# A change to a kernel

A Trainium2 kernel in Tile. Each change is traced through the code before it is run; then its result is given, and at the end why.

## The inputs

From the reference program:

~~~python
kernel_name = 'mk_perceiver_d2_seqx_r4_8e91da'
~~~

The reference program's inputs, by name, type and shape:

~~~text
x: float32 [32, 64, 256]
ctx_1024: float32 [32, 1601, 256]
mask_BxS2_ik0: int32 [32, 1601]
L0_xattn_wq: float32 [256, 256]
L0_xattn_bq: float32 [256]
L0_xattn_wk: float32 [256, 256]
L0_xattn_bk: float32 [256]
L0_xattn_wv: float32 [256, 256]
L0_xattn_bv: float32 [256]
L0_xattn_wo: float32 [256, 256]
L0_xattn_bo: float32 [256]
L0_attn_basis_q: float32 [32, 256]
L0_attn_phase_q: float32 [256, 32]
L0_attn_amp_q: float32 [256, 32]
L0_attn_basis_k: float32 [32, 256]
L0_attn_phase_k: float32 [256, 32]
L0_attn_amp_k: float32 [256, 32]
L0_attn_basis_v: float32 [32, 256]
L0_attn_phase_v: float32 [256, 32]
L0_attn_amp_v: float32 [256, 32]
L0_attn_basis_o: float32 [32, 256]
L0_attn_phase_o: float32 [256, 32]
L0_attn_amp_o: float32 [256, 32]
L0_ffn_Wg: float32 [256, 1]
L0_ffn_Wq: float32 [256, 256]
L0_ffn_Wk: float32 [256, 256]
L0_ffn_Wv: float32 [256, 256]
L0_ffn_Wo: float32 [256, 256]
L1_xattn_q_w: float32 [256, 256]
L1_xattn_q_b: float32 [256]
L1_xattn_k_w: float32 [256, 256]
L1_xattn_k_b: float32 [256]
L1_xattn_v_w: float32 [256, 256]
L1_xattn_v_b: float32 [256]
L1_attn_ln_gamma: float32 [256]
L1_attn_ln_beta: float32 [256]
L1_attn_w_qkv: float32 [256, 3072]
L1_attn_w_out: float32 [1024, 256]
L1_attn_log_temp: float32 [1]
L1_ffn_Wq: float32 [256, 512]
L1_ffn_bq: float32 [512]
L1_ffn_bn_gamma: float32 [64]
L1_ffn_bn_beta: float32 [64]
L1_ffn_sub_key0: float32 [32, 32]
L1_ffn_sub_key1: float32 [32, 32]
L1_ffn_expert_down: float32 [256, 256]
L1_ffn_expert_up: float32 [256, 256]
~~~

## The kernel

This version passes the check below. Parts that the changes do not touch are left out, as marked.

~~~python
import math
from contextlib import ExitStack
import concourse.bass as bass
import concourse.tile as tile
from concourse import bass_isa, mybir
from concourse._compat import with_exitstack
from concourse.masks import make_identity
F32 = mybir.dt.float32
F32R = mybir.dt.float32r
BF16 = mybir.dt.bfloat16
I32 = mybir.dt.int32
AF = mybir.ActivationFunctionType
ALU = mybir.AluOpType
AX = mybir.AxisListType
PSUM = bass.MemoryType.PSUM
DRAM = bass.MemoryType.DRAM
P = 128
NB, NQ, D = 32, 64, 256
NT = NB * NQ // P
NTOK = NB * NQ
NG = NB // 4
NK = 1601
NCH = (NK + P - 1) // P
NKP = NCH * P
# ... lines 25 to 34 left out
def drain(steps):
# ... lines 36 to 40 left out
class Kernel:
    def __init__(self, ctx, tc, ins, out):
# ... lines 43 to 45 left out
        self.const = ctx.enter_context(tc.tile_pool(name="const", bufs=1))
        self.X = self.const.tile([P, NT, D], F32, tag="X", name="X")
        self.ident = self.const.tile([P, P], F32, tag="ident", name="ident")
# ... lines 49 to 53 left out
        self.sc = ctx.enter_context(tc.tile_pool(name="sa1_sc", bufs=1))
        keep = ctx.enter_context(tc.tile_pool(name="keep", bufs=1, space=DRAM))
# ... lines 56 to 58 left out
        self.mh = self.const.tile([P, NT], F32, tag="mh", name="mh")
# ... lines 60 to 184 left out
    def biases(self, wp, n, which):
        b = self.WNAMES[n][3]
        got = []
        for x in which:
# ... lines 189 to 191 left out
            else:
                got.append(self.load_cols(wp, full, 2, f"b{x}{n}"))
        return got
    def stream_setup(self, wp, bg, bank):
        nc, ins = self.nc, self.ins
        self.wo = self.load_weight(wp, "L0_xattn_wo")
        self.bo = self.load_row(wp, ins["L0_xattn_bo"], D, "bo0")
        for n, x in ((0, "v"), (1, "q"), (1, "k"), (1, "v")):
            dict(q=self.bq, k=self.bk, v=self.bv)[x].extend(self.biases(wp, n, x))
        yield
        self.wT = wp.tile([P, D], F32, tag="wT", name="wT")
        self.woT = wp.tile([NH, D], F32, tag="woT", name="woT")
        self.basT = wp.tile([P, 2, P], F32, tag="basT", name="basT")
        ph = bg.tile([P, 2, 4 * NH], F32, tag="kz", name="ph")
        am = bg.tile([P, 2, 4 * NH], F32, tag="pT", name="am")
        bas = bg.tile([P, D], F32, tag="kT", name="bas")
        for i, x in enumerate("qkvo"):
            sl = slice(i * NH, (i + 1) * NH)
            self.load_natural(ph[:, :, sl], ins[f"L0_attn_phase_{x}"])
            self.load_natural(am[:, :, sl], ins[f"L0_attn_amp_{x}"])
            nc.sync.dma_start(bas[sl], ins[f"L0_attn_basis_{x}"])
# ... lines 213 to 222 stand in the diff
            nc.gpsimd.memset(self.blk[h, h], 1.0)
        self.blkb = wp.tile([P, P], BF16, tag="blkb", name="blkb")
        nc.vector.tensor_copy(self.blkb, self.blk)
        yield
        self.eye = wp.tile([P, NQ], F32, tag="eye", name="eye")
        nc.vector.tensor_tensor(self.eye, self.ident[:, :64], self.ident[:, 64:], ALU.add)
# ... lines 229 to 234 left out
        self.tri = wp.tile([P, NQ], F32, tag="tri", name="tri64")
        for h in (slice(0, 64), slice(64, P)):
            nc.vector.tensor_copy(self.tri[h], tri[h, h])
        yield
        self.v2 = wp.tile([P, 4, 8, 32], F32, tag="v2", name="v2")
        nc.gpsimd.memset(self.v2, 0.0)
        nc.gpsimd.memset(self.v2[:, :, :, 16:17], 1.0)
# ... lines 242 to 246 left out
        tp = bank("set_wt")
# ... lines 248 to 251 left out
        tp = bank("set_wo")
# ... lines 253 to 259 left out
        tp = bank("set_bt")
# ... lines 261 to 266 left out
        for c0 in (0, half):
            n = min(half, NK - c0)
            mi = bg.tile([NB, half], I32, tag="kz", name=f"mi{c0}")
# ... lines 270 to 272 left out
            mf = bg.tile([NB, half], BF16, tag="pT", name=f"mf{c0}")
# ... lines 274 to 276 left out
    def temperature(self):
        nc, sc = self.nc, self.sc
# ... lines 279 to 282 left out
        temp = yield from self.exact_exp(sc, lt, "sa1_ex")
# ... lines 284 to 293 left out
        self.temp = temp
# ... lines 295 to 309 left out
            t = bg.tile([P, D], F32, tag="sp", name=f"sa1_{x}_t")
# ... lines 311 to 315 left out
    def weight_pieces(self, which):
        if which == "L1_attn_w_qkv":
            return [
                (self.ins[which][i * P : (i + 1) * P, c : c + 256], self.wid[i, :, c : c + 256])
                for i in range(2) for c in range(0, 3 * INNER, 256)
            ]
        return [
            (
                self.ins[which][i * P : (i + 1) * P, :], self.wod[:, i, :]
# ... lines 325 to 327 left out
    def weight_max(self, bg, which, got):
        nc = self.nc
        for i, (src, _) in enumerate(self.weight_pieces(which)):
            shape = [P] + list(src.shape)[1:]
            w = bg.tile(shape, F32, tag="sp", name=f"{which}_a{i}")
            nc.sync.dma_start(w, src)
            for _ in range(4):
                yield
            nc.vector.tensor_reduce(
                got[:, i : i + 1], w, AX.X, ALU.max,
# ... lines 338 to 347 stand in the diff
        nc = self.nc
        for i, (src, dst) in enumerate(self.weight_pieces(which)):
            shape = [P] + list(src.shape)[1:]
            w = bg.tile(shape, F32, tag="sp", name=f"{which}_b{i}")
# ... lines 352 to 354 left out
            r = bg.tile(shape, BF16, tag="spr", name=f"{which}_r{i}")
            nc.gpsimd.tensor_scalar(w, w, self.wscale[which][1], MAGIC, ALU.mult, ALU.add)
            yield
            yield
            nc.vector.tensor_scalar(r, w, MAGIC, 127.0, ALU.subtract, ALU.min)
# ... lines 360 to 363 left out
    def twice_normed(self, small, bg, t):
        nc = self.nc
        h = bg.tile([P, D], F32, tag="sp", name=f"sa1_h{t}")
        for i, src in enumerate((self.X[:, t, :], h)):
# ... lines 368 to 388 left out
    def stream(self):
        nc, tc, ins = self.nc, self.tc, self.ins
        with ExitStack() as ctx:
            def pool(tag, bufs=1, **kw):
                return ctx.enter_context(tc.tile_pool(name=f"st_{tag}", bufs=bufs, **kw))
            wp = pool("wp")
# ... lines 395 to 400 left out
            small = pool("s", 4)
            work = pool("w", 2)
# ... lines 403 to 419 left out
            def bank(name):
                banks[0] += 1
                banks[1] ^= 1
                return ps_m.tile([P, 512], F32, tag=f"mm{banks[1]}", name=name)
# ... lines 424 to 523 left out
            def finish(n, t):
                name = f"xa{n}_{t}"
                raw = bg.tile([P, 8, NQ], F32, tag="fraw", name=f"{name}_raw")
                nc.scalar.copy(raw, acc)
                yield
                yield
                o = yield from heads_out(raw, name, "f")
                nc.vector.tensor_tensor(o, o, self.bv[n], ALU.add)
                x = self.X[:, t, :]
# ... lines 533 to 536 left out
                oT = yield from flipped(o, name, "f")
                ao = bank(f"{name}_ao")
# ... lines 539 to 541 left out
                    )
                nc.vector.tensor_tensor(o, ao[:, :D], self.bo, ALU.add)
# ... lines 544 to 609 stand in the diff
                    yield
                    o = yield from heads_out(raw, f"{name}_{g}_{t}")
                    oT = yield from flipped(o, f"{name}_{g}_{t}")
                    yield from out(t, oT)
            def values(g, name, xT, w, cols):
                vp = bank(f"{name}_v{g}").rearrange("p (b n) -> p b n", n=P)
# ... lines 616 to 625 left out
                nc.scalar.copy(
                    self.v2[:, :, :, :16], vp.rearrange("p b (a d) -> p b a d", d=16)
                )
            def self0(g):
# ... lines 630 to 645 left out
                qT = bg.tile([P, 2, 2 * P], F32, tag="qf", name=f"sa0_qT{g}")
# ... lines 647 to 654 left out
                kT = bg.tile([P, 2, 2 * P], F32, tag="kT", name=f"sa0_kT{g}")
# ... lines 656 to 675 left out
            def ffn0(g):
# ... lines 677 to 684 left out
                def two(tag):
                    return small.tile([P, 2], F32, tag=f"ff_{tag}", name=f"ff0_{tag}{g}")
# ... lines 687 to 709 left out
                own, rank = two("own"), two("rank")
# ... lines 711 to 728 left out
                mask = wide("mask", BF16)
# ... lines 730 to 735 left out
                qT = bg.tile([P, 2, 2 * P], F32, tag="qf", name=f"ff0_qT{g}")
# ... lines 737 to 739 left out
                kT = bg.tile([P, 2, 2 * P], F32, tag="kT", name=f"ff0_kT{g}")
# ... lines 741 to 758 left out
            seq = []
# ... lines 760 to 770 left out
            def load(i, raw=None):
                if raw is None:
                    raw = inp.tile([P, 2, KG], F32, tag="raw", name=f"raw{i}", bufs=3)
                for b, k0, n, o in spans(i):
                    nc.sync.dma_start(
                        raw[:, :, o : o + n],
                        ins["ctx_1024"][b % NB, :, k0 : k0 + n].rearrange(
                            "(c p) n -> p c n", p=P
                        ),
                    )
                return raw
            def split(i):
                raw, n = raws.pop(i), 2 * width(i)
                hi = inp.tile([P, 2, KG], F32R, tag="chi", name=f"chi{i}", bufs=3)
                lo = inp.tile([P, 2, KG], F32R, tag="clo", name=f"clo{i}", bufs=3)
                nc.scalar.copy(hi[:, :, :n], raw[:, :, :n])
                (nc.vector if i < 2 else nc.gpsimd).tensor_tensor(
# ... lines 788 to 794 stand in the diff
                    for r in range(3 if g < 5 else 2)
                ]
                for g in range((NCH + 1) // 2)
            ]
            for ring in vring:
# ... lines 800 to 828 stand in the diff
                        ks[:, :, :, o : o + n],
                    )
            def weight(n, x):
                p, tag, k = (inp, "raw", 3) if n else (bg, ("kz", "pT")[x - 1], 1)
                raw = p.tile([P, 2, D], F32, tag=tag, name=f"wraw{n}_{x}", bufs=k)
                self.load_natural(raw, ins[self.WNAMES[n][x]])
                return raw
# ... lines 836 to 841 stand in the diff
                turn = len(seq) // 2
                def keys(i):
                    m = 2 * width(i)
                    hi, lo = parts[i]
                    n = layer(seq[i][0][0])
                    for b, _ in seq[i]:
                        if b not in kds:
                            kds[b] = dkv.tile([3, D, NKP], BF16, tag="kd", name=f"kd{b}")
                        keyed[b] = keyed.get(b, 0) + 1
                    r = work.tile([P, 2, KG], F32, tag="kr", name=f"kr{i}")
                    kp = bank(f"kp{i}").rearrange("p (c n) -> p c n", c=2)
# ... lines 853 to 861 left out
                    for oc in range(2):
                        nc.vector.tensor_scalar(
                            r[:, oc, :m], kp[:, oc, :m], self.bk[n][:, oc : oc + 1], None,
# ... lines 865 to 872 stand in the diff
                    w_ = width(i)
                    (b, c), (b1, _) = seq[i]
                    ring = vring[c // 2]
                    v = ring[(b if b == b1 else b // 2) % len(ring)]
                    for j, (b, c) in enumerate(seq[i]):
                        vs[b, c] = v[:, j]
                    vp = bank(f"vp{i}").rearrange("p (i d) -> p i d", i=2)
                    for i1 in range(2):
                        o = slice(i1 * w_, (i1 + 1) * w_)
# ... lines 882 to 889 left out
                    nc.scalar.copy(
                        v[:w_, :, :, :16], vp[:w_].rearrange("p c (h d) -> p c h d", d=16)
                    )
                    return 12 * D
# ... lines 894 to 917 stand in the diff
                        fetched(i + 3)
                        fetched(i + 4)
# ... lines 920 to 923 left out
            mms = [wp.tile([P, 2, 3], BF16, tag=f"mm{r}", name=f"mm_{r}") for r in range(4)]
            for mm in mms:
                nc.gpsimd.memset(mm[:, :, 0:1], 1.0)
            def fetch(u):
                b, q4 = divmod(u, 4)
                while keyed.get(b, 0) < NCH:
                    made[0] += next(proj)
                tick(b)
                first, NA = (1, 98) if layer(b) == 0 else (0, 99)
                k = kp_.tile([P, 4, NKE], BF16, tag="kst", name=f"kst{u}")
                for s, part in enumerate(PARTS):
                    nc.sync.dma_start(
                        k[s : 96 : 6],
                        kds[b][part, 64 * q4 : 64 * q4 + 64, :NKE].rearrange("(h d) n -> d h n", d=16),
# ... lines 938 to 943 left out
            def tokens(u):
                b, q4 = divmod(u, 4)
                return qsts[b // 4], 4 * q4, slice((b % 4) * NQ, (b % 4 + 1) * NQ)
            def maxima(u):
# ... lines 948 to 950 left out
                mx = small.tile([P, 2, 4], F32, tag="mx", name=f"mx{u}")
                mm = mms[u % 4]
                for p in range(2):
                    for g, (k0, n) in enumerate(NATGROUPS):
                        sp = ps_n.tile([P, 512], F32, tag="sp", name=f"sp{u}_{p}_{g}")
# ... lines 956 to 969 left out
                rp = ps_t.tile([P, 512], F32, tag="tp", name=f"rp{u}")
# ... lines 971 to 980 left out
            def probabilities(u, i):
# ... lines 982 to 984 left out
                two = min(2, NCH - 2 * i)
                m = min(P, NK - 2 * i * P)
                sp = ps_t.tile([P, 2, 4, NQ], F32, tag="tp", name=f"tp{u}_{i}")
# ... lines 988 to 997 left out
            def weighted(u, i, e):
                b, q4 = divmod(u, 4)
                slot = 2 * q4 + b % 2
                for c in range(2 * i, min(2 * i + 2, NCH)):
                    m = min(P, NK - c * P)
                    for h in range(4):
                        nc.tensor.matmul(
                            acc[32 * h : 32 * h + 17, slot, :], vs[b, c][:m, 4 * q4 + h, :],
                            e[:m, c - 2 * i, h, :], start=(c == 0), stop=(c == NCH - 1),
                        )
            NU = 2 * NB * 4
            proj = projections()
            made = [0]
            def keys_values(target, slack=0.0):
                while made[0] < target * PER_BATCH and (
                    banks[0] < 2 or made[0] < (target - slack) * PER_BATCH
                ):
                    got = next(proj, None)
                    if got is None:
                        return
                    made[0] += got
            ends, spare, groups, current = [], [], [], []
            def prepare():
# ... lines 1021 to 1027 stand in the diff
                for queue in (ends, spare):
                    while queue:
                        n, t, steps = queue[0]
                        if next(steps, True) is None:
                            return
                        queue.pop(0)
                        if n == 1:
                            spare.append((2, t, self.twice_normed(small, bg, t)))
                        elif n == 0 and t % 2 == 1:
                            g = t // 2
                            groups.append((128 + 16 * g - 2, self0(g)))
                            groups.append((128 + 16 * g - 1, ffn0(g)))
            def group_step():
                while current or groups:
                    if not current:
                        groups.sort(key=lambda x: x[0])
                        current.append(groups.pop(0)[1])
                    if next(current[0], True) is None:
                        return
                    current.pop()
            raws = {0: load(0)}
# ... lines 1049 to 1068 left out
            steps = queries(0, 0)
# ... lines 1070 to 1093 left out
            for u in range(NU):
                b, q4 = divmod(u, 4)
                if u in (2, 3, 4):
                    self.load_x(1 << (u - 1), 1 << (u - 1))
                if u in (8, 132):
                    spare.append((2, 0, prepare() if u == 8 else self.affine_grids(bg)))
                if u % 16 == 1 and u + 15 < NU:
                    groups.append((u + 15, queries(*divmod((u + 15) // 16, NG))))
                if u + 2 < NU and u + 2 not in ksts:
                    fetch(u + 2)
                nat = maxima(u + 1) if u + 1 < NU else iter(())
                for i in range(4):
                    for _ in range((3, 3, 3, 0)[i]):
                        next(nat, None)
                    for done in late:
                        weighted(*done)
                        if done[1] == 6 and done[0] % 8 == 7:
                            n, t = divmod(done[0] // 8, NT)
                            ends.append((n, t, finish(n, t)))
# ... lines 1113 to 1124 stand in the diff
                    pass
            for done in late:
                weighted(*done)
            ends.append((1, NT - 1, finish(1, NT - 1)))
# ... lines 1129 to 1140 stand in the diff
        m2 = pool.tile([P, 1], F32, tag="gr_m", name=f"{name}_m")
        f = pool.tile([P, 1], F32, tag="gr_f", name=f"{name}_f")
        c = pool.tile([P, 1], F32, tag="gr_c", name=f"{name}_c")
        s = pool.tile([P, 1], F32, tag=f"{name}_s", name=f"{name}_s")
        inv = pool.tile([P, 1], F32, tag=f"{name}_i", name=f"{name}_i")
        nc.vector.tensor_scalar(m2, m, 1e-8, None, ALU.max)
# ... lines 1147 to 1157 stand in the diff
        return drain(self.grid_steps(pool, m, name))
    def times(self, pool, a, b, name):
        t = pool.tile([P, 1], F32, tag=name, name=name)
        self.nc.vector.tensor_tensor(t, a, b, ALU.mult)
        return t
# ... lines 1163 to 1167 left out
    def exact_exp(self, pool, x, name):
# ... lines 1169 to 1175 left out
        nc.vector.tensor_scalar(n, n, MAGIC, None, ALU.subtract)
# ... lines 1177 to 1188 left out
    def l1_self(self, one, qk):
        nc, tc, sc = self.nc, self.tc, self.sc
        temp = self.temp
        with ExitStack() as ctx:
            keep = ctx.enter_context(tc.tile_pool(name="sa1_keep", bufs=1))
            small = ctx.enter_context(tc.tile_pool(name="sa1_small", bufs=2))
            psum = ctx.enter_context(tc.tile_pool(name="sa1_ps", bufs=1, space=PSUM))
            wout = keep.tile([P, 8, D], BF16, tag="wout", name="sa1_wout")
            v2 = keep.tile([P, NB, 512], BF16, tag="v2", name="sa1_v2")
# ... lines 1198 to 1207 left out
            def two(name, tags=(0, 1, 2, 3)):
# ... lines 1209 to 1211 left out
            def whole(name, shape, dt=F32):
                return fl.tile(shape, dt, tag=name.split("@")[0], name=f"sa1_{name}")
# ... lines 1214 to 1216 left out
            for i in range(2):
                nc.sync.dma_start(wi[:, i, :], self.wid[i])
            nc.sync.dma_start(h[:, 15:, :], self.hd[:, 15:, :])
# ... lines 1220 to 1226 stand in the diff
                r = whole(f"hr@{g}", [P, 4, D], BF16)
                b = whole(f"hb@{g}", [P, 4, D], BF16)
                nc.scalar.activation(y, h[:, 4 * g : 4 * g + 4, :], AF.Identity, scale=i_h)
                nc.vector.tensor_scalar(r, y, MAGIC, MAGIC, ALU.add, ALU.subtract)
                nc.vector.tensor_tensor(b, y, r, ALU.is_lt)
                tp = two(f"sa1_ht{g}").rearrange("p (c i n) -> p c i n", c=2, n=P)
                for cc in range(2):
                    for i in range(4):
                        x = slice(cc * P, (cc + 1) * P)
# ... lines 1236 to 1242 left out
                nc.scalar.copy(dst[:, 0], tp[:, 0])
# ... lines 1244 to 1246 left out
            def qkv(n, name):
# ... lines 1248 to 1273 left out
                return t, v2[:, 2 * b2 : 2 * b2 + 2, :]
            mx = sc.tile([P, 48], F32, tag="mxq", name="sa1_mxq")
            steps = self.pk_setup(one, two)
            for n in range(48):
                t, _ = qkv(n, "sa1_m")
                nc.vector.tensor_reduce(
                    mx[:, n : n + 1], t, AX.XY, ALU.max, apply_absolute_value=True
                )
                if n % 2:
                    next(steps, None)
# ... lines 1284 to 1290 stand in the diff
            def scaled(n, x, k, c, share):
                t = whole(f"fi@s{n}", list(x.shape))
                if n % share == share - 1:
# ... lines 1294 to 1297 left out
            def floored(t, dst):
                nc.vector.tensor_scalar(dst, t, MAGIC, MAGIC, ALU.add, ALU.subtract)
# ... lines 1300 to 1311 left out
            def dots(t, name, tags=(0, 1, 2, 3)):
                d = two(name, tags).rearrange("p (j a k) -> p j a k", j=2, k=NQ)
                for p in range(8):
                    for b2 in range(2):
                        n = slice(b2 * NQ, (b2 + 1) * NQ)
                        for j in range(2):
                            r = slice(64 * j, 64 * j + 64)
# ... lines 1319 to 1323 left out
            mx = sc.tile([P, NT], F32, tag="mxd", name="sa1_mxd")
            for t in range(NT):
                d = dots(t, f"sa1_dm{t}")
# ... lines 1327 to 1333 stand in the diff
            k2 = self.times(sc, self.times(sc, sq, i_d, "sa1_k2a"), temp, "sa1_k2")
            rows = rz.rearrange("p t j a -> p t (j a)")
            held = {0: dots(0, "sa1_dq0", (0, 1))}
            for t in range(NT + 2):
                if t + 1 < NT:
                    held[t + 1] = dots(t + 1, f"sa1_dq{t + 1}", (0, 1))
                if t < NT:
# ... lines 1341 to 1344 left out
                    top = small.tile([P, 16], F32, tag="top", name=f"sa1_top{t}")
                    tr = small.tile([P, 16], F32, tag="tr", name=f"sa1_topr{t}")
                    tb = small.tile([P, 16], F32, tag="tb", name=f"sa1_topb{t}")
                    tn = small.tile([P, 16], BF16, tag="tn", name=f"sa1_topn{t}")
                    nc.scalar.activation(y, d, AF.Identity, scale=k2)
                    nc.vector.tensor_reduce(top, d, AX.X, ALU.max)
                    nc.vector.tensor_scalar(r, y, MAGIC, MAGIC, ALU.add, ALU.subtract)
                    nc.vector.tensor_scalar(top, top, k2, None, ALU.mult)
                    nc.vector.tensor_tensor(b, y, r, ALU.is_lt)
# ... lines 1354 to 1360 left out
                if 1 <= t <= NT:
                    r, b, tn = held[t - 1]
                    u = two(f"sa1_u{t - 1}", (2, 3)).rearrange("p (j a k) -> p j a k", j=2, k=NQ)
                    for j in range(2):
                        a = slice(8 * j, 8 * j + 8)
                        nc.tensor.matmul(u[:, j], self.identb, r[:, a], start=True, stop=False)
                        nc.tensor.matmul(u[:, j], negb, b[:, a], start=False, stop=False)
                        nc.tensor.matmul(
                            u[:, j], self.identb,
                            tn[:, a].unsqueeze(2).to_broadcast([P, 8, NQ]),
# ... lines 1371 to 1373 left out
                    nc.scalar.activation(et, u.rearrange("p j a k -> p (j a) k"), AF.Exp, scale=s_d)
                    half = whole(f"half@{t}", [P, 16, NQ // 2])
                    part = whole(f"part@{t}", [P, 16, NQ // 4])
# ... lines 1377 to 1379 left out
                    nc.gpsimd.tensor_tensor(
                        part, half[:, :, : NQ // 4], half[:, :, NQ // 4 :], ALU.add
                    )
# ... lines 1383 to 1389 stand in the diff
                if t < NT:
                    et = e(t).rearrange("p (a k) -> p a k", k=NQ)
# ... lines 1392 to 1397 left out
                    nc.gpsimd.tensor_tensor(
                        x_, et, rows[:, t].unsqueeze(2).to_broadcast([P, 16, NQ]), ALU.mult
                    )
                    nc.vector.tensor_scalar(rf, xf, MAGIC, MAGIC, ALU.add, ALU.subtract)
                    nc.vector.tensor_tensor(bf, xf, rf, ALU.is_lt)
                    held[t] = r, b
                if 1 <= t <= NT:
                    r, b = held[t - 1]
                    tp = two(f"sa1_tp{t - 1}", (0, 1)).rearrange(
# ... lines 1407 to 1420 left out
                if t >= 2:
                    aT = held.pop(t - 2)
                    ox = two(f"sa1_ox{t - 2}", (2, 3)).rearrange(
                        "p (x m n) -> p x m n", x=2, n=P
                    )
                    for mm in range(4):
                        for b2 in range(2):
                            for j in range(2):
                                for x in range(2):
                                    r_ = slice(64 * x, 64 * x + 64)
                                    n = mm * P + j * 64
                                    nc.tensor.matmul(
                                        ox[64 * j : 64 * j + 64, x, mm, 64 * b2 : 64 * b2 + 64],
                                        v2[r_, 2 * (t - 2) + b2, n : n + 64],
# ... lines 1435 to 1438 left out
                    nc.vector.tensor_reduce(
                        mx[:, t - 2 : t - 1], ox, AX.X, ALU.max, apply_absolute_value=True
# ... lines 1441 to 1447 stand in the diff
            mf = sc.tile([P, NT // 4], F32, tag="mxf", name="sa1_mxf")
            fps = []
            last = None
            for t in range(NT + 1):
# ... lines 1452 to 1459 left out
                if last:
                    n, dst = t - 1, last[1]
                    floored(last[0], dst.rearrange("p c n -> p (c n)"))
                    if n % 4 == 0:
                        fps.append(two(f"sa1_fp{n}").rearrange("p (t d) -> p t d", d=D))
# ... lines 1465 to 1469 left out
                    if n % 4 == 3:
                        nc.vector.tensor_reduce(
                            mf[:, n // 4 : n // 4 + 1], fps[-1], AX.XY, ALU.max,
                            apply_absolute_value=True,
# ... lines 1474 to 1480 stand in the diff
            for g in range(4):
                y = whole(f"{'y' if g < 3 else 'fi'}@f{g}", [P, 4, D])
                for i in (slice(0, 2), slice(2, 4)) if g == 0 else (slice(0, 4),):
                    nc.scalar.activation(y[:, i], fps[g][:, i], AF.Identity, scale=k4)
                ys.append(y)
            def add(t, n):
# ... lines 1487 to 1489 left out
                nc.vector.tensor_scalar(r, y, MAGIC, MAGIC, ALU.add, ALU.subtract)
                nc.vector.tensor_tensor(b, y, r, ALU.is_lt)
                nc.vector.tensor_tensor(r, r, b, ALU.subtract)
                x = self.X[:, t : t + n, :]
                nc.vector.scalar_tensor_tensor(x, r, s_f, x, ALU.mult, ALU.add)
            return self.pk_front(ctx, qk, add, two)
# ... lines 1496 to 1498 left out
    def pk_setup(self, one, psum):
        nc, ins, NKEY = self.nc, self.ins, self.NKEY
        def tile(name, shape):
            return one.tile(shape, F32, tag=name, name=f"pk_{name}")
# ... lines 1503 to 1545 left out
        tp = psum("pk_kt")
# ... lines 1547 to 1549 left out
        tp = psum("pk_dt")
# ... lines 1551 to 1565 left out
    def pk_front(self, ctx, qk, add, two):
        nc, tc = self.nc, self.tc
        small = ctx.enter_context(tc.tile_pool(name="pk_fs", bufs=2))
        work = ctx.enter_context(tc.tile_pool(name="pk_fw", bufs=2))
        flat = qk.rearrange("p t s a n -> p (t s a n)").bitcast(F32)
        hT = flat[:, : 2 * NTOK].rearrange("p (c n) -> p c n", c=2)
        qT = flat[:, 2 * NTOK : 6 * NTOK].rearrange("p (c n) -> p c n", c=4)
# ... lines 1573 to 1656 left out
        def one(name):
            return small.tile([P, 1], F32, tag=name, name=f"pk_{name}")
# ... lines 1659 to 1683 left out
    def l1_ffn(self, hT, qT, G):
        nc, tc = self.nc, self.tc
        NE, NKEY, PAD, SENT, HIT = self.NE, self.NKEY, self.PAD, self.SENT, self.HIT
        with ExitStack() as ctx:
            big = ctx.enter_context(tc.tile_pool(name="pk_big", bufs=1))
            small = ctx.enter_context(tc.tile_pool(name="pk_small", bufs=2))
            work = ctx.enter_context(tc.tile_pool(name="pk_w", bufs=2))
# ... lines 1691 to 1696 left out
            def bank(name, tag):
                return psum.tile([P, 512], F32, tag=tag, name=name, bufs=1 + (tag in "bce"))
# ... lines 1699 to 1730 left out
            def scores(t):
                sp = bank(f"pk_sp{t}", "b")
# ... lines 1733 to 1832 left out
            raws, nps, ws, prs, wps, aTs, ops = {}, {}, {}, {}, {}, {}, {}
# ... lines 1834 to 1896 left out
    def run(self):
        self.stream()
        with self.tc.tile_pool(name="pk_one", bufs=1) as one, self.tc.manual_schedule():
# ... lines 1900 to 1926 left out
~~~

## The check

Each version is built for the chip and then run in the instruction-level simulator with its race detector on. The run must end, and the outputs must be finite and agree with the reference within bounds. A version can fail by a data race, a semaphore race, a deadlock, NaN or inf, wrong values, a read of memory that it has not written, or a refusal by the build. The simulator fills memory that was never written with NaN and refuses most reads of bytes that still belong to an earlier tile. Tile gives a tile its slot at its first write; tiles of one tag take their slots in the order in which the code first writes them, while other ready work may be reordered; a deadlock over slots is found when the kernel is built. The race detector takes semaphore waits and drains, with what follows from them, as order. Queue order serves between TensorE's matmuls and transposes, except in the row-tile case below; on another engine it does not order a compute instruction's write after an earlier compute instruction's read, whatever the distance. It also counts as data races, when nothing orders them, two engines on one PSUM bank and 32-partition quadrant, reads included; two matmuls from different row tiles of one tiling mode into one bank and quadrant; and two Pool instructions in which different Q7 cores both read or both write the same 16 partitions, the cores being counted from each operand's start partition. A wait on an engine's compute instruction covers its earlier compute instructions. Most reads of SBUF or PSUM bytes last written under another tensor's name are refused, padding included.

## Change 1, to the kernel above

~~~diff
--- before.py
+++ after.py
@@ -213,10 +213,12 @@
             yield
         self.wff = [self.load_weight(wp, f"L0_ffn_W{x}") for x in "qkvo"]
         self.wg = self.load_cols(wp, ins["L0_ffn_Wg"].rearrange("n o -> (n o)"), 2, "wg")
-        self.own = wp.tile([P, 8], F32, tag="own", name="own")
+        self.own = wp.tile([P, 4], F32, tag="own", name="own")
+        own8 = bg.tile([P, 8], F32, tag="o", name="own8")
         nc.vector.tensor_reduce(
-            self.own, self.ident.rearrange("p (h d) -> p h d", d=16), AX.X, ALU.add
+            own8, self.ident.rearrange("p (h d) -> p h d", d=16), AX.X, ALU.add
         )
+        nc.vector.tensor_tensor(self.own, own8[:, :4], own8[:, 4:], ALU.add)
         self.blk = wp.tile([P, P], F32, tag="blk", name="blk")
         nc.gpsimd.memset(self.blk, 0.0)
         for h in (slice(0, 64), slice(64, P)):
@@ -338,10 +340,9 @@
                 apply_absolute_value=True,
             )
         yield
-    def weight_grid(self, which, got):
-        m = self.all_max(self.sc, got, f"{which}_am")
-        for _ in range(6):
-            yield
+    def weight_grid(self, which, got, bank):
+        m = self.all_max(self.sc, got, f"{which}_am", bank)
+        yield
         self.wscale[which] = yield from self.grid_steps(self.sc, m, f"{which}_g")
         yield
     def weight_round(self, bg, which):
@@ -544,66 +545,74 @@
                 nc.vector.tensor_tensor(x, x, o, ALU.add)
                 yield
             def attention(g, name, qT, kT, mask, out):
-                def own_keys(t, c):
-                    kz = bg.tile([P, 2, 8, NQ], F32, tag="kz", name=f"{name}_kz{g}_{t}_{c}")
-                    for b in range(2):
-                        nc.gpsimd.tensor_tensor(
-                            kz[:, b],
-                            kT[:, c, (2 * t + b) * NQ : (2 * t + b + 1) * NQ]
-                            .unsqueeze(1).to_broadcast([P, 8, NQ]),
-                            self.own.unsqueeze(2).to_broadcast([P, 8, NQ]), ALU.mult,
-                        )
+                def own_keys(t):
+                    kz = bg.tile([P, 2, 2, 4, NQ], F32, tag="kz", name=f"{name}_kz{g}_{t}")
+                    for c in range(2):
+                        for b in range(2):
+                            n = 2 * t + b
+                            nc.gpsimd.tensor_tensor(
+                                kz[:, c, b],
+                                kT[:, c, n * NQ : (n + 1) * NQ]
+                                .unsqueeze(1).to_broadcast([P, 4, NQ]),
+                                self.own.unsqueeze(2).to_broadcast([P, 4, NQ]), ALU.mult,
+                            )
                         yield
                     return kz
                 for t in range(2):
                     e = bg.tile([P, 2, 8, NQ], F32, tag="e", name=f"{name}_e{g}_{t}")
-                    kz = yield from own_keys(t, 0)
-                    for c in range(2):
-                        sp = bank(f"{name}_s{g}_{t}_{c}").rearrange("p (h k) -> p h k", k=NQ)
+                    kz = yield from own_keys(t)
+                    yield
+                    for s in range(2):
+                        sp = bank(f"{name}_s{g}_{t}_{s}").rearrange(
+                            "p (c h k) -> p c h k", c=2, k=NQ
+                        )
                         if mask is not None:
                             nc.tensor.matmul(
-                                sp, self.blkb,
+                                sp.rearrange("p c h k -> p (c h) k"), self.blkb,
                                 mask[:, t, :].unsqueeze(1).to_broadcast([P, 8, NQ]),
                                 start=True, stop=False,
                             )
-                        for b in range(2):
-                            n = 2 * t + b
-                            nc.tensor.matmul(
-                                sp[64 * b : 64 * b + 64], qT[:, c, n * NQ : (n + 1) * NQ],
-                                kz[:, b].rearrange("p h k -> p (h k)"),
-                                start=mask is None, stop=True,
-                            )
-                        mx = small.tile([P, 8], F32, tag="mx8", name=f"{name}_mx{g}_{t}_{c}")
+                        for c in range(2):
+                            for b in range(2):
+                                n = 2 * t + b
+                                r = slice(64 * (s ^ b), 64 * (s ^ b) + 64)
+                                nc.tensor.matmul(
+                                    sp[64 * b : 64 * b + 64, c].rearrange("p h k -> p (h k)"),
+                                    qT[r, c, n * NQ : (n + 1) * NQ],
+                                    kz[r, c, b].rearrange("p h k -> p (h k)"),
+                                    start=mask is None, stop=True,
+                                )
+                        sp = sp.rearrange("p c h k -> p (c h) k")
+                        mx = small.tile([P, 8], F32, tag="mx8", name=f"{name}_mx{g}_{t}_{s}")
                         nc.vector.tensor_reduce(mx, sp, AX.X, ALU.max)
                         nc.vector.tensor_tensor(
-                            e[:, c], sp, mx.unsqueeze(2).to_broadcast([P, 8, NQ]), ALU.subtract
+                            e[:, s], sp, mx.unsqueeze(2).to_broadcast([P, 8, NQ]), ALU.subtract
                         )
                         yield
-                        nc.scalar.activation(e[:, c], e[:, c], AF.Exp)
-                        if c == 0:
-                            kz = yield from own_keys(t, 1)
+                        nc.scalar.activation(e[:, s], e[:, s], AF.Exp)
                     yield
                     pT = bg.tile([P, 8, P], F32, tag="pT", name=f"{name}_pT{g}_{t}")
-                    for c in range(2):
-                        tp = bank(f"{name}_tp{g}_{t}_{c}").rearrange("p (a n) -> p a n", n=P)
+                    for s in range(2):
+                        tp = bank(f"{name}_tp{g}_{t}_{s}").rearrange("p (a n) -> p a n", n=P)
                         for pp in range(4):
                             nc.tensor.transpose(
                                 tp[:, pp, :],
-                                e[:, c, 2 * pp : 2 * pp + 2, :].rearrange("p j k -> p (j k)"),
+                                e[:, s, 2 * pp : 2 * pp + 2, :].rearrange("p j k -> p (j k)"),
                                 self.ident,
                             )
-                        nc.scalar.copy(pT[:, 4 * c : 4 * c + 4, :], tp)
+                        nc.scalar.copy(pT[:, 4 * s : 4 * s + 4, :], tp)
                         yield
                     av = bank(f"{name}_av{g}_{t}").rearrange("p (s q) -> p s q", q=NQ)
                     for b in range(2):
                         for q4 in range(4):
                             for hh in range(4):
-                                p, j = (4 * q4 + hh) // 2, hh % 2
+                                j = hh % 2
                                 r = slice(64 * j, 64 * j + 64)
+                                pp = 4 * (q4 % 2 ^ b) + 2 * (q4 // 2) + hh // 2
                                 nc.tensor.matmul(
                                     av[32 * hh : 32 * hh + 32, 2 * q4 + b, :],
-                                    self.v2[r, 2 * t + b, p, :],
-                                    pT[r, p, 64 * b : 64 * b + 64], start=True, stop=True,
+                                    self.v2[r, 2 * t + b, (4 * q4 + hh) // 2, :],
+                                    pT[r, pp, 64 * b : 64 * b + 64], start=True, stop=True,
                                 )
                     raw = bg.tile([P, 8, NQ], F32, tag="kz", name=f"{name}_raw{g}_{t}")
                     nc.scalar.copy(raw, av)
@@ -788,7 +797,7 @@
                     lo[:, :, :n], raw[:, :, :n], hi[:, :, :n].bitcast(F32), ALU.subtract
                 )
                 return hi, lo
-            kds, vs, ksts, cuts, wanted = {}, {}, {}, [], []
+            kds, vs, ksts, cuts, loads = {}, {}, {}, [], []
             vring = [
                 [
                     vp_.tile([P, 2, 16, 17], F32, tag=f"v{g}_{r}", name=f"v{g}_{r}")
@@ -800,29 +809,36 @@
                 for v in ring:
                     nc.gpsimd.memset(v[:, :, :, 16:17], 1.0)
             def tick(b=-1):
+                while b < 0 and loads:
+                    loads.pop(0)()
+                left = 2
                 for one in list(cuts):
-                    while next(one[1], True) is None:
-                        if one[0] > b:
+                    work = one[1] != "store"
+                    if one[0] > b and work:
+                        if left == 0:
+                            continue
+                        left -= 1
+                    while True:
+                        one[1] = next(one[2], None)
+                        if one[1] is None:
+                            cuts.remove(one)
+                        if one[1] is None or one[0] > b:
                             break
-                    else:
-                        cuts.remove(one)
-                while b < 0 and wanted:
-                    wanted.pop(0)()
             def upper(x):
                 return x.bitcast(BF16).rearrange("p c (n t) -> p c n t", t=2)[:, :, :, 1]
             def parted(i, x, quick):
                 m = 2 * width(i)
                 ks = work.tile([P, 3, 2, KG], BF16, tag="ks", name=f"ks{i}")
                 eng = nc.vector if quick else nc.gpsimd
-                yield
+                yield "work"
                 x = x[:, :, :m]
                 nc.scalar.copy(ks[:, 0, :, :m], upper(x))
                 eng.tensor_tensor(x, x, upper(x), ALU.subtract)
                 eng.tensor_tensor(ks[:, 2, :, :m], x, upper(x), ALU.subtract)
                 if not quick:
-                    yield
+                    yield "work"
                 nc.scalar.copy(ks[:, 1, :, :m], upper(x))
-                yield
+                yield "store"
                 for b, k0, n, o in spans(i):
                     nc.sync.dma_start(
                         kds[b][:, :, k0 : k0 + n].rearrange("s (c p) n -> p s c n", p=P),
@@ -836,6 +852,7 @@
             def cut(raw, n, x):
                 return self.split_fp32r(wp, raw, f"w{n}_{x}", f"w{x}")
             keyed = {}
+            NEVER = 2 * NB
             def projections():
                 parts = {0: split(0)}
                 wk, wv = cut(wraw.pop(), 0, 1), None
@@ -865,8 +882,7 @@
                             ALU.add,
                         )
                     steps = parted(i, r, i < 10)
-                    next(steps)
-                    cuts.append((seq[i][0][0], steps))
+                    cuts.append([seq[i][0][0], next(steps), steps])
                     return 12 * m
                 def values(i):
                     hi, lo = parts.pop(i)
@@ -894,24 +910,27 @@
                 def fetched(i):
                     if i < len(seq) and i not in raws and i not in parts:
                         raws[i] = None
-                        wanted.append(lambda: raws.update({i: load(i)}))
+                        loads.append(lambda: raws.update({i: load(i)}))
                 def halved(i):
-                    if i < len(seq):
-                        wanted.append(lambda: parts.update({i: split(i)}))
+                    parts[i] = split(i)
+                    return
+                    yield
                 parts[1] = split(1)
                 two = []
                 for i in range(len(seq)):
-                    while i not in parts:
-                        wanted.pop(0)()
+                    for one in [x for x in cuts if x[0] == NEVER + i]:
+                        next(one[2], None)
+                        cuts.remove(one)
                     yield keys(i)
-                    halved(i + 2)
+                    if i + 2 < len(seq):
+                        cuts.append([NEVER + i + 2, "work", halved(i + 2)])
                     if i == 0:
                         wv = cut(wraw.pop(), 0, 2)
                     if i == turn - 2:
-                        wanted.append(lambda: two.append(weight(1, 1)))
+                        loads.append(lambda: two.append(weight(1, 1)))
                     elif i == turn - 1:
                         wk = cut(two[0], 1, 1)
-                        wanted.append(lambda: two.append(weight(1, 2)))
+                        loads.append(lambda: two.append(weight(1, 2)))
                         fetched(i + 3)
                     elif i == turn:
                         wv = cut(two[1], 1, 2)
@@ -1021,7 +1040,7 @@
                 for which, n in (("L1_attn_w_qkv", 24), ("L1_attn_w_out", 8)):
                     got = self.sc.tile([P, n], F32, tag=f"wm{n}", name=f"{which}_m")
                     yield from self.weight_max(bg, which, got)
-                    yield from self.weight_grid(which, got)
+                    yield from self.weight_grid(which, got, bank)
                     yield from self.weight_round(bg, which)
                 yield from self.temperature()
             def end_step():
@@ -1113,12 +1132,12 @@
                             next(ends[-1][2])
                     if i == 3:
                         next(nat, None)
-                    tick()
                     late = [
                         (u, j, probabilities(u, j)) for j in range(2 * i, min(2 * i + 2, 7))
                     ]
                     banks[0] = 0
                     group_step()
+                    tick()
                     keys_values(LEAD + (4 * u + i + 1) / 16.0, 0.15)
                     end_step()
                 for _ in nat:
@@ -1129,12 +1148,14 @@
             while ends or spare:
                 end_step()
             assert not groups and not current
-    def all_max(self, pool, cols, name):
+    def all_max(self, pool, cols, name, bank):
         nc = self.nc
         part = pool.tile([P, 1], F32, tag="am_part", name=f"{name}_part")
         got = pool.tile([P, 1], F32, tag=name, name=name)
         nc.vector.tensor_reduce(part, cols, AX.X, ALU.max)
-        nc.gpsimd.partition_all_reduce(got, part, P, bass_isa.ReduceOp.max)
+        tp = bank(f"{name}_all")[:, :P]
+        nc.tensor.matmul(tp, part.to_broadcast([P, P]), self.ident, start=True, stop=True)
+        nc.vector.tensor_reduce(got, tp, AX.X, ALU.max)
         return got
     def grid_steps(self, pool, m, name):
         nc = self.nc
@@ -1147,11 +1168,10 @@
         nc.vector.tensor_scalar(f, m2, 1.0 / 127.0, None, ALU.mult)
         yield
         nc.vector.tensor_scalar(f.bitcast(I32), f.bitcast(I32), 0x7F800000, None, ALU.bitwise_and)
-        nc.vector.tensor_scalar(s, f, 0.5, None, ALU.mult)
-        for _ in range(3):
+        for i in range(2):
             yield
-            nc.vector.tensor_scalar(c, s, 127.0, m2, ALU.mult, ALU.is_lt)
-            nc.vector.scalar_tensor_tensor(s, c, 1.0, s, ALU.add, ALU.mult)
+            nc.vector.tensor_scalar(c, f if i == 0 else s, 127.0, m2, ALU.mult, ALU.is_lt)
+            nc.vector.scalar_tensor_tensor(s, c, 1.0, f if i == 0 else s, ALU.add, ALU.mult)
         nc.vector.reciprocal(inv, s)
         return s, inv
     def grid(self, pool, m, name):
@@ -1220,7 +1240,7 @@
             nc.sync.dma_start(wout, self.wod)
             nc.vector.tensor_scalar(negb, self.ident, -1.0, None, ALU.mult)
             fl = first.enter_context(tc.tile_pool(name="sa1_hf", bufs=2))
-            s_h, i_h = self.grid(sc, self.all_max(sc, self.mh, "sa1_mhm"), "sa1_gh")
+            s_h, i_h = self.grid(sc, self.all_max(sc, self.mh, "sa1_mhm", two), "sa1_gh")
             s_w, s_o = self.wscale["L1_attn_w_qkv"][0], self.wscale["L1_attn_w_out"][0]
             for g in range(4):
                 y = whole(f"hy@{g}", [P, 4, D])
@@ -1284,7 +1304,7 @@
             for _ in steps:
                 pass
             unit = self.times(sc, s_h, s_w, "sa1_hw")
-            m = self.times(sc, self.all_max(sc, mx, "sa1_mq"), unit, "sa1_mqs")
+            m = self.times(sc, self.all_max(sc, mx, "sa1_mq", two), unit, "sa1_mqs")
             s_q, i_q = self.grid(sc, m, "sa1_gq")
             k1 = self.times(sc, unit, i_q, "sa1_k1")
             c1 = self.below(sc, k1, "sa1_c1")
@@ -1327,7 +1347,7 @@
                 nc.vector.tensor_reduce(
                     mx[:, t : t + 1], d, AX.XY, ALU.max, apply_absolute_value=True
                 )
-            m = self.times(sc, self.all_max(sc, mx, "sa1_md"), temp, "sa1_m1")
+            m = self.times(sc, self.all_max(sc, mx, "sa1_md", two), temp, "sa1_m1")
             sq = self.times(sc, s_q, s_q, "sa1_sq")
             m = self.times(sc, m, sq, "sa1_m2")
             s_d, i_d = self.grid(sc, m, "sa1_gd")
@@ -1383,7 +1403,7 @@
                     held[t - 1] = part
             flat = rz.rearrange("p t j a -> p (t j a)")
             nc.vector.reciprocal(flat, flat)
-            s_a, i_a = self.grid(sc, self.all_max(sc, flat, "sa1_ma"), "sa1_ga")
+            s_a, i_a = self.grid(sc, self.all_max(sc, flat, "sa1_ma", two), "sa1_ga")
             nc.vector.tensor_scalar(flat, flat, i_a, None, ALU.mult)
             mx = sc.tile([P, NT], F32, tag="mxo", name="sa1_mxo")
             for t in range(NT + 2):
@@ -1441,7 +1461,7 @@
                     )
                     nc.scalar.copy(e(t - 2), ox)
             unit = self.times(sc, s_a, s_q, "sa1_aq")
-            m = self.times(sc, self.all_max(sc, mx, "sa1_mo"), unit, "sa1_mos")
+            m = self.times(sc, self.all_max(sc, mx, "sa1_mo", two), unit, "sa1_mos")
             s_v, i_v = self.grid(sc, m, "sa1_gv")
             k3 = self.times(sc, unit, i_v, "sa1_k3")
             c3 = self.below(sc, k3, "sa1_c3")
@@ -1474,7 +1494,7 @@
                         )
                 last = (y, oi) if t < NT else None
             unit = self.times(sc, s_v, s_o, "sa1_vo")
-            m = self.times(sc, self.all_max(sc, mf, "sa1_mf"), unit, "sa1_mfs")
+            m = self.times(sc, self.all_max(sc, mf, "sa1_mf", two), unit, "sa1_mfs")
             s_f, i_f = self.grid(sc, m, "sa1_gf")
             k4 = self.times(sc, unit, i_f, "sa1_k4")
             ys = []
~~~

### Trace

1. Hunks in order.
- `stream_setup`: `self.own` goes from [P, 8] to [P, 4]; a new `own8` in `bg` tag "o" feeds it.
- `weight_grid`: takes `bank`, with fewer yields.
- `attention`: one `kz` [P, 2, 2, 4, NQ] per `t`, score matmuls on 64 rows, a loop over `s`, a new `pT` index `pp`.
- `wanted` becomes `loads`; `tick` is rewritten and works on three-element lists; `parted` yields "work" or "store".
- `NEVER`, `cuts.append([...])`, `halved` as a generator, forced steps before `keys(i)`.
- `prepare` passes `bank`; `tick()` moves after `group_step()`.
- `all_max`: a PSUM tile from `bank`, a matmul with `self.ident` and a VectorE reduce replace the Pool all-reduce.
- `grid_steps`: two corrections that start from `f`.
- Seven `all_max` calls in `l1_self` pass `two`: mhm, mq, md, ma, mo, mf and their grids (six names printed, plus the `weight_grid` use with `bank`).

2. Correction to the last line of step 1: the `l1_self` calls are `sa1_mhm`, `sa1_mq`, `sa1_md`, `sa1_ma`, `sa1_mo`, `sa1_mf`, which is six.

3. Does `own` still select heads? `own8[p, h]` is 1 where p // 16 = h. Adding `own8[:, :4]` and `own8[:, 4:]` gives 1 where (p // 16) % 4 = h. Both parts are written by the reduce just before the add, under the name `own8`. The 64-row contraction separates the two halves, so head 8c + 4·half + h is selected.

4. Do the score matmuls mix row tiles in one bank and quadrant? With s = 0, b = 0 uses rows 0–63 into partitions 0–63, and b = 1 uses rows 64–127 into partitions 64–127. With s = 1 the rows swap and `bank` has toggled to the other tag. Both values of `c` keep the row tile of their b. Within one `sp` tile each bank and quadrant therefore sees one 64-row tile. The mask matmul uses 128 rows, which is another tiling mode. `start=mask is None` at c = 1 clears the c = 0 bits only after that half is complete, and the Trainium skill's PSUM page says `first_mm` clears bits and not data.

5. Does `pp` find the right probability? `e[64b+q, s, 4c+h]` holds head 8c + 4(s^b) + h. The transposes put it at `pT[64*(h%2)+k, 4s + 2c + h//2, 64b+q]`. For head 4·q4 + hh, c = q4 // 2 and s = (q4 % 2) ^ b, so the index is 4·(q4%2 ^ b) + 2·(q4//2) + hh//2, as written. Trial: q4 = 3, b = 1, hh = 2 gives 0 + 2 + 1 = 3, that is s = 0, c = 1, pair 1; half = 0^1 = 1, head 8 + 4 + 2 = 14 = 4·3 + 2. The `v2` pair is 7, which agrees. In `av`, quadrant hh takes only row tile hh % 2.

6. Does `kz` keep its slot size? 2·2·4·64 = 1024 floats, against 2·8·64 = 1024 before. It is fully written over c and b before the matmuls.

7. Is the new `tick` consistent? `parted` entries start as "work"; after "store" is yielded the entry may emit its DMA on the next call without using up `left`. `halved` runs `split` and ends at its first `next`, so it is removed from `cuts`. `NEVER` is 64, above every `b`, so `tick(b)` never forces a split to its end, and `projections` forces it before `keys(i)`. A forced split needs `raws[i]` filled by `loads`, which only `tick()` with b < 0 empties. The ticks before the main loop are in lines left out, so this remains open and carries no weight.

8. Is `grid_steps` equal to the old one? `f` is the power of two at or below m2/127. The old loop began at f/2, whose first test holds because (f/2)·127 ≤ m2/2 < m2, so it reached f. The two remaining trips are those now written. `s` is written at i = 0 before it is read at i = 1.

9. Is the new `all_max` right in value and operands? `part.to_broadcast([P, P])` as stationary and `self.ident` as moving give tp[m, n] = part[n] for every m. Only `[:, :P]` is written and read. The output stays in one bank, VectorE reads PSUM legally, and the product with an identity leaves the maximum on every partition. In `weight_grid` the bank is written and reduced with no yield between.

10. Is a PSUM slot free at each `l1_self` call? `two` yields tiles viewed as `"p (j a k) -> p j a k"` with j = 2, a = 8, k = 64: 1024 floats, 4096 bytes, two banks. The default tags are `(0, 1, 2, 3)` and the pool is `sa1_ps` with `bufs=1`. Four such tiles take 16 KiB, which is all 8 banks per partition on the Trainium skill's PSUM page.
- `sa1_mhm`: no earlier `two` tile is pending in what is printed.
- `sa1_mq`, `sa1_md`: the maxima have been reduced before, and `held = {0: dots(...)}` comes after `md`.
- `sa1_ma`: the last `u` was consumed by the `Exp` activation.
- `sa1_mo`: each `ox` is copied out by `nc.scalar.copy(e(t - 2), ox)` in its own trip.
These close, each on the last consumer standing before the call.

11. What about `sa1_mf`? In the loop before it, `if n % 4 == 0: fps.append(two(f"sa1_fp{n}").rearrange("p (t d) -> p t d", d=D))` runs at n = 0, 4, 8, 12. Each tile is [P, 4, 256], 4096 bytes, two banks. At n = 3, 7, 11, 15 the reduce fills `mf`, but that is not the last read. The last read is `nc.scalar.activation(y[:, i], fps[g][:, i], AF.Identity, scale=k4)` for g = 0..3, after the call. So all four tiles are live at the call, and 4 × 4096 = 16384 bytes is the whole of PSUM.

12. Can the new tile `sa1_mf_all` get a slot? It takes one of the four tags, each with one slot, each held by an `fps` tile. Lines 1209 to 1211 are left out, but whichever tag is picked, no ninth bank exists. Its first write, the matmul in `all_max`, must wait for the release of that `fps` tile, which needs its `activation`. That activation needs `k4 = self.times(sc, unit, i_f, "sa1_k4")`, `i_f` comes from `self.grid(sc, m, "sa1_gf")`, `m` from `self.all_max(sc, mf, "sa1_mf", two)`, and that from the matmul. The cycle is closed. The removed Pool reduce worked in SBUF and needed no bank, so the old code had no such wait.

13. Could the slot be freed earlier instead? That would leave `fps[g]` read after its bytes went to another tile, which is a lesser possibility of another kind. Tile releases a tile only after all its accessors, and the activations are accessors, so the wait stands.

14. Forecast: attention, grids and the cutter close as far as printed. The certain fault on every schedule is the slot cycle at `sa1_mf`, with PSUM full of the four `fps` tiles. It should be found when the kernel is built, before anything in the simulator, and so reported as a deadlock.

Verdict before the run: it deadlocks (chance of passing: 4 in 100).

### Result

The version deadlocked.

~~~text
DeadlockException: Deadlock detected!
Tile sa1_mf_all_76758 (needed by I-76759, InstMatmult from kernel.py::1157) is waiting for a slot of tag 'ps3' of pool 'sa1_ps' (bufs=1); all of that tag's slots are held by sa1_fp0_76560.
If the tiles on a line above must be live at the same time, raise bufs= for their tag or give some of them another tag.
  line 1943, in kernel: with tile.TileContext(nc) as tc:
~~~

## Why change 1 failed

Another version passed the same check. Against the failing version (the hunks that bear on the fault; 4 others are left out):

~~~diff
--- before.py
+++ after.py
@@ -1153,6 +1164,9 @@
         part = pool.tile([P, 1], F32, tag="am_part", name=f"{name}_part")
         got = pool.tile([P, 1], F32, tag=name, name=name)
         nc.vector.tensor_reduce(part, cols, AX.X, ALU.max)
+        if bank is None:
+            nc.gpsimd.partition_all_reduce(got, part, P, bass_isa.ReduceOp.max)
+            return got
         tp = bank(f"{name}_all")[:, :P]
         nc.tensor.matmul(tp, part.to_broadcast([P, P]), self.ident, start=True, stop=True)
         nc.vector.tensor_reduce(got, tp, AX.X, ALU.max)
@@ -1494,7 +1508,7 @@
                         )
                 last = (y, oi) if t < NT else None
             unit = self.times(sc, s_v, s_o, "sa1_vo")
-            m = self.times(sc, self.all_max(sc, mf, "sa1_mf", two), unit, "sa1_mfs")
+            m = self.times(sc, self.all_max(sc, mf, "sa1_mf", None), unit, "sa1_mfs")
             s_f, i_f = self.grid(sc, m, "sa1_gf")
             k4 = self.times(sc, unit, i_f, "sa1_k4")
             ys = []
~~~

In `l1_self`, `sa1_ps` has `bufs=1`, and `two` uses tags 0 to 3. A `two` tile holds 4096 bytes per partition, so four fill 16 KiB, all eight PSUM banks. With NT = 16, `fps.append(two(f"sa1_fp{n}")...)` runs at n = 0, 4, 8 and 12. Their last reads are `nc.scalar.activation(y[:, i], fps[g][:, i], AF.Identity, scale=k4)`, written after the call `self.all_max(sc, mf, "sa1_mf", two)`.

The changed `all_max` takes a fifth tile there. The message says `sa1_mf_all` waits for tag `ps3`, held by `sa1_fp0`. The matmul waits for that tile's release. The release waits for the activation of `fps[0]`, which needs `k4`, hence `i_f`, hence the maximum, hence the matmul. The rule, that tiles of one tag share `bufs` slots and release follows all accessors, is Tile's; the message names holder and waiter.

The repair passes `None` for `sa1_mf` and gives `all_max` a branch with `nc.gpsimd.partition_all_reduce(got, part, P, bass_isa.ReduceOp.max)`. It works in SBUF and takes no bank, so the cycle is cured. The other five calls keep `two`: at `sa1_ma` and `sa1_mo`, for example, the earlier tiles' last consumers stand before the call.

On a chip. The build stops while the instructions are being ordered, so no program exists and nothing reaches a chip.

The trace in hindsight. Steps 11 and 12 decided it: four live `fps` tiles and the chain from activation back to matmul. The message confirms the waiter and adds the tag, `ps3`, and its holder, `sa1_fp0`.

Step 1 is false in "Seven `all_max` calls in `l1_self`"; the diff has six, as step 2 corrects.

Step 4's "`bank` has toggled to the other tag" is a guess, since other steps may call `bank` between the `yield` and the second `s`.

Step 7 was left open on lines left out. Four hunks of the passing version are left out, so what it does with that order is not shown. Whether the failing order of loads and splits would also fail in the simulator is not run, and this result does not settle it.

To carry over. When a reduction moved from Pool to a matmul takes a PSUM tile, list the tiles of that pool still awaiting a read at each call; if that read needs the reduction's result and every slot is held, the build deadlocks.
